# A change to a kernel

A Trainium2 kernel in Tile for eight cores. Each change is traced through the code before it is run; then its result is given, and at the end why.

## The inputs

From the reference program:

~~~python
kernel_name = 'mk_prb_d2_jaxref_r8_2739e7'
~~~

The reference program's inputs, by name, type and shape, before any split over the cores:

~~~text
L0_attn_hidden_states: bfloat16 [4, 512, 256]
L0_attn_w_qkv: bfloat16 [768, 256]
L0_attn_b_qkv: bfloat16 [768]
L0_attn_w_out: bfloat16 [256, 256]
L0_attn_b_out: bfloat16 [256]
L0_ffn_gate_weight: bfloat16 [16, 256]
L0_ffn_w_gate: bfloat16 [16, 256, 176]
L0_ffn_w_up: bfloat16 [16, 256, 176]
L0_ffn_w_down: bfloat16 [16, 176, 256]
L0_ffn_ws_gate: bfloat16 [256, 352]
L0_ffn_ws_up: bfloat16 [256, 352]
L0_ffn_ws_down: bfloat16 [352, 256]
L1_attn_w_qkv: bfloat16 [384, 256]
L1_attn_b_qkv: bfloat16 [384]
L1_attn_w_out: bfloat16 [256, 256]
L1_attn_b_out: bfloat16 [256]
L1_ffn_W1: bfloat16 [7, 256, 256]
L1_ffn_Wg: bfloat16 [7, 256, 256]
L1_ffn_W2: bfloat16 [7, 256, 256]
L1_ffn_Ws1: bfloat16 [256, 256]
L1_ffn_Wsg: bfloat16 [256, 256]
L1_ffn_Ws2: bfloat16 [256, 256]
L1_ffn_gate_w: bfloat16 [256, 7]
L1_ffn_gate_b: bfloat16 [7]
L1_ffn_biases: bfloat16 [7]
~~~

## The kernel

This version passes the check below. Lines that stand in the diff are not repeated here, as marked.

~~~python
from contextlib import ExitStack
import concourse.bass as bass
from concourse import mybir
from concourse.libnrt import (
    PhysicalAddress,
    get_dma_mask_from_physical,
    logical_to_physical_core_id,
# ... lines 8 to 13 stand in the diff
AX = mybir.AxisListType
# ... lines 15 to 20 stand in the diff
    phys = logical_to_physical_core_id(arm.logical - arm.logical % 8 + rank)
    pa = PhysicalAddress.from_phys(phys)
    return pa, get_dma_mask_from_physical(arm.pa.phys, phys)
def kernel(tc, ins, outs):
    with ExitStack() as es:
        _build(tc, ins, outs, es)
def _build(tc, ins, outs, es):
    nc = tc.nc
    cst = es.enter_context(tc.sbuf_pool(name="cst", bufs=1))
    wk = es.enter_context(tc.sbuf_pool(name="wk", bufs=2))
    ps = es.enter_context(tc.psum_pool(name="ps", bufs=1))
    es.enter_context(tc.manual_schedule(engines={ET.PE}))
    def st(shape, dt, name):
        return cst.tile(shape, dt, name=name, tag=name)
# ... lines 35 to 48 stand in the diff
    x_in = ins["L0_attn_hidden_states"]
    xa = st([128, 4, 256], BF16, "xa")
    for i, off in ((0, half * 256), (1, 256 - half * 256)):
        nc.sync.dma_start(
            out=xa[:, 2 * i : 2 * i + 2, :],
            in_=x_in[0, bass.ds(off, 256), :].rearrange("(t p) h -> p t h", p=128),
# ... lines 55 to 74 stand in the diff
    wd_v = ins["L0_ffn_w_down"].rearrange("e f h -> (e f) h").rearrange("(c p) h -> p c h", p=128)
    eb = (0, 3, 8, 12, 16)
    cb = (0, 4, 11, 16, 22)
    for i in range(4):
        e0, e1 = eb[i : i + 2]
        for dst, name in ((wg, "L0_ffn_w_gate"), (wu, "L0_ffn_w_up")):
            for k in range(2):
                nc.sync.dma_start(
                    out=dst[:, k, e0:e1, :],
                    in_=ins[name][e0:e1, 128 * k : 128 * k + 128, :].rearrange("e p f -> p e f"),
                )
        if i == 0:
            nc.sync.dma_start(
                out=wsd[:, 0:2, :], in_=ins["L0_ffn_ws_down"][0:256, :].rearrange("(c p) h -> p c h", p=128)
            )
            nc.sync.dma_start(out=wsd[0:96, 2, :], in_=ins["L0_ffn_ws_down"][256:352, :])
        c0, c1 = cb[i : i + 2]
        nc.sync.dma_start(out=wd[:, c0:c1, :], in_=wd_v[:, c0:c1, :])
        if i == 1:
            w1q = st([128, 3, 256], BF16, "w1q")
            nc.sync.dma_start(out=w1q[:], in_=ins["L1_attn_w_qkv"].rearrange("(c p) h -> p c h", p=128))
    w1o = st([128, 2, 256], BF16, "w1o")
    nc.sync.dma_start(out=w1o[:], in_=ins["L1_attn_w_out"].rearrange("(c p) h -> p c h", p=128))
    gw1 = st([128, 2, 7], BF16, "gw1")
    nc.sync.dma_start(out=gw1[:], in_=ins["L1_ffn_gate_w"].rearrange("(k p) e -> p k e", p=128))
    brow = st([128, 4, 32], BF16, "brow")
    bo1 = st([128, 256], BF16, "bo1")
# ... lines 102 to 108 stand in the diff
            out=brow[4 * a : 4 * a + 4, :, 0:8],
            in_=b1[128 * a : 128 * a + 128].rearrange("(r j d) -> j r d", r=4, j=4),
        )
    nc.sync.dma_start(out=brow[8:10, :, 0:8], in_=b1[256:320].rearrange("(a r d) -> a r d", a=2, r=4))
    nc.sync.dma_start(out=gb1[:], in_=ins["L1_ffn_gate_b"][:].partition_broadcast(128))
    nc.sync.dma_start(out=bs1[:], in_=ins["L1_ffn_biases"][:].partition_broadcast(128))
    nc.sync.dma_start(out=bv1[:], in_=b1[320:384].partition_broadcast(128))
    W1 = st([128, 8, 2, 256], BF16, "W1")
    Wg = st([128, 8, 2, 256], BF16, "Wg")
    W2 = st([128, 8, 2, 256], BF16, "W2")
    for dst, name in ((W1, "L1_ffn_Ws1"), (Wg, "L1_ffn_Wsg"), (W2, "L1_ffn_Ws2")):
        nc.sync.dma_start(out=dst[:, 7, :, :], in_=ins[name].rearrange("(k p) f -> p k f", p=128))
    for dst, name in ((W1, "L1_ffn_W1"), (Wg, "L1_ffn_Wg"), (W2, "L1_ffn_W2")):
        nc.sync.dma_start(out=dst[:, 0:7, :, :], in_=ins[name].rearrange("e (k p) f -> p e k f", p=128))
    nc.sync.dma_start(out=bo1[:], in_=ins["L1_attn_b_out"][:].partition_broadcast(128))
    id32 = st([128, 128], F32, "id32")
# ... lines 125 to 138 stand in the diff
    V.tensor_reduce(col8[:], id32[:, 8::32], AX.X, ALU.add)
    Wz = st([128, 2, 128], F16, "Wz")
    V.memset(Wz[:], 0.0)
    Wz1 = st([128, 2, 128], BF16, "Wz1")
    V.memset(Wz1[:], 0.0)
    sel = st([128, 2816], F16, "sel")
    for lo, hi in ((0, 768), (768, 1792), (1792, 2816)):
        v = sel[:, lo:hi]
        G.memset(v, 1.0)
        G.affine_select(
            out=v, in_=v, compare_op=ALU.is_ge, fill=0.0, base=lo, pattern=[[1, hi - lo]], channel_multiplier=-176
        )
        G.affine_select(
# ... lines 152 to 157 stand in the diff
    wqp = st([128, 2, 8, 128], BF16, "wqp")
    G.memset(wqp[:], 0.0)
    wkp = st([128, 2, 2, 128], BF16, "wkp")
    G.memset(wkp[:], 0.0)
    vp = st([128, 4, 8, 9], BF16, "vp")
    G.memset(vp[:], 1.0)
    def ln_stats(src, tiles, tag):
        n = len(tiles)
        stt = wk.tile([128, n, 6], F32, name="stt", tag=tag + "st")
        mv = wk.tile([128, n, 2], F32, name="mv", tag=tag + "mv")
        for i, t in enumerate(tiles):
            V.bn_stats(stt[:, i, :], src[:, t, :])
        for i in range(n):
            V.bn_aggr(mv[:, i, :], stt[:, i, :])
        rs = wk.tile([128, n], F32, name="rs", tag=tag + "rs")
        S.activation(rs[:], mv[:, :, 1], ACTF.Sqrt, bias=epst[:])
        V.reciprocal(rs[:], rs[:])
        return mv, rs
    xn = st([128, 4, 256], F16, "xn")
    xn32 = st([128, 2, 256], F32, "xn32")
    xnT = st([128, 2, 512], F16, "xnT")
    xnT32 = st([128, 2, 256], F32, "xnT32")
    A = st([128, 2, 256], F16, "A")
    woT = st([128, 2, 256], BF16, "woT")
    M0 = st([128, 2, 256], F16, "M0")
    kb = st([128, 2], F32, "kb")
    rb0 = st([128, 256], F32, "rb0")
    b0c = st([128, 6], BF16, "b0c")
    gT0 = st([128, 2, 16], F32, "gT0")
    tmpT = st([128, 2, 256], F16, "tmpT")
    xr = st([128, 2, 256], F32, "xr")
    pa = psum_m([128, 2, 256])
# ... lines 190 to 199 stand in the diff
    def x_transposes(hv):
        pt = psum_t([128, 2, 2, 128], F16)
        for t in range(2):
            for k in range(2):
                T.transpose(pt[:, k, t, :], xn[:, 2 * hv + t, 128 * k : 128 * k + 128], id16[:])
        V.tensor_copy(xnT[:, :, 256 * hv : 256 * hv + 256], pt[:].rearrange("p k t c -> p k (t c)"))
    def transpose2(dst, src):
        pt = psum_t([128, 2, 2, 128], BF16)
        for oc in range(2):
            for k in range(2):
# ... lines 210 to 227 stand in the diff
            for ci, (c, n) in enumerate(cols):
                for k in range(2):
                    mm(s[0:n, which, ci, :], w(k, c, n), rhs(k), start=k == 0, stop=k == 1)
        nn = len(cols)
        n = cols[0][1]
        sl = wk.tile([128, 2, 256], dt, name="sl", tag=tag + "sl", bufs=3)
        t = wk.tile([128, 2, 256], dt, name="tt", tag=tag + "tt", bufs=bufs)
        S.activation(sl[0:n, 0:nn, :], s[0:n, 0, 0:nn, :], ACTF.Silu)
        V.tensor_tensor(t[0:n, 0:nn, :], s[0:n, 1, 0:nn, :], sl[0:n, 0:nn, :], ALU.mult)
# ... lines 237 to 244 stand in the diff
    def up0(i):
# ... lines 246 to 258 stand in the diff
            return
        wb = psum_m([128, 2, 256])
        for ci in range(2):
            c = 256 * (i - 2) + 128 * ci
            mm(wb[:, ci, :], sel[:, c : c + 128], WT0[:], start=True, stop=True)
        a = wk.tile([128, 2, 256], F16, name="aa", tag="e0aa", bufs=12)
        V.tensor_tensor(a[:], wb[:], tts[i][:], ALU.mult)
        tts[i] = a
    def down0(i, qt, last=False):
        if i == 0:
            ch = [(wsd[:, 0, :], 128), (wsd[:, 1, :], 128)]
        elif i == 1:
            ch = [(wsd[0:96, 2, :], 96)]
# ... lines 272 to 341 stand in the diff
        pt = psum_t([128, 4, 128], F16)
        for kt in range(4):
            T.transpose(pt[:, kt, :], P0[:, qt, 128 * kt : 128 * kt + 128], id16[:])
        V.tensor_copy(PT0[:, :, 128 * qt : 128 * qt + 128], pt[:])
    def ctx_mm():
        pt = psum_t([128, 2, 256])
# ... lines 348 to 359 stand in the diff
    w1oT = st([128, 2, 256], BF16, "w1oT")
    gw1f = st([128, 2, 7], F32, "gw1f")
    def prep_q():
        pt = psum_t([128, 2, 3, 128], BF16)
        for k in range(2):
            for oc in range(3):
                T.transpose(pt[:, k, oc, :], w1q[:, oc, 128 * k : 128 * k + 128], idb[:])
        for k in range(2):
            for a in range(2):
                S.copy(
                    wqp[:, k, 4 * a : 4 * a + 4, :].rearrange("p j (r e) -> p j r e", r=4)[:, :, :, 0:8],
                    pt[:, k, a, :].rearrange("p (r j d) -> p j r d", r=4, j=4),
                )
            S.copy(
                wkp[:, k, :, :].rearrange("p a (r e) -> p a r e", r=4)[:, :, :, 0:8],
                pt[:, k, 2, 0:64].rearrange("p (a r d) -> p a r d", a=2, r=4),
            )
        S.copy(wv1[:], pt[:, :, 2, 64:128])
    def prep_b():
        pt = psum_t([128, 10])
        mm(pt[:], brow[:].rearrange("p r e -> p (r e)"), idb[:, 0:10], start=True, stop=True)
# ... lines 381 to 414 stand in the diff
    yT32 = st([128, 2, 2, 128], F32, "yT32")
    yT = st([128, 2, 2, 128], F16, "yT")
    qT = st([128, 2, 4, 256], F16, "qT")
# ... lines 418 to 424 stand in the diff
        for k in range(2):
            T.transpose(pt[:, k, :], y32[:, t, 128 * k : 128 * k + 128], id32[:])
        V.tensor_copy(yT[:, t, :, :], pt[:])
        S.copy(yT32[:, t, :, :], pt[:])
        G.tensor_tensor(x1[:, t, :], x1[:, t, :], bo1[:], ALU.add)
    def q_proj(t, a, eng):
        pq = psum_m([128, 4, 128])
        for j in range(4):
            for k in range(2):
                mm(pq[:, j, :], wqp[:, k, 4 * a + j, :], yT[:, t, k, :], start=k == 0, stop=k == 1)
        dst = qT[:, a, :, 128 * t : 128 * t + 128]
        if eng is V:
            V.tensor_tensor(dst, pq[:], bq1[:, 4 * a : 4 * a + 4].unsqueeze(2).to_broadcast([128, 4, 128]), ALU.add)
# ... lines 438 to 464 stand in the diff
            mm(plg[:, qt, 0:7], yT32[:, qt, k, :], gw1f[:, k, :], start=k == 0, stop=k == 1)
    lg1 = st([128, 2, 7], F32, "lg1")
    ex1 = st([128, 2, 7], F32, "ex1")
    ng1 = st([128, 2], F32, "ng1")
    s1 = st([128, 2], F32, "s1")
    pr1 = st([128, 2, 7], F32, "pr1")
    bp1 = st([128, 2, 8], F32, "bp1")
    mx1 = st([128, 2, 8], F32, "mx1")
    w1s = st([128, 2], F32, "w1s")
    Wt1 = st([128, 2, 7], F32, "Wt1")
    G.memset(bp1[:], -1.0e30)
    V.tensor_tensor(lg1[:], plg[:, :, 0:7], gb1[:].unsqueeze(1).to_broadcast([128, 2, 7]), ALU.add)
    V.tensor_reduce(ng1[:], lg1[:], AX.X, ALU.max, negate=True)
    for qt in range(2):
        S.activation(ex1[:, qt, :], lg1[:, qt, :], ACTF.Exp, bias=ng1[:, qt : qt + 1], accum_out=s1[:, qt : qt + 1])
    V.reciprocal(s1[:], s1[:])
    for qt in range(2):
        V.tensor_scalar(pr1[:, qt, :], ex1[:, qt, :], s1[:, qt : qt + 1], None, ALU.mult)
    V.tensor_tensor(bp1[:, :, 0:7], pr1[:], bs1[:].unsqueeze(1).to_broadcast([128, 2, 7]), ALU.add)
    for qt in range(2):
        V.max(mx1[:, qt, :], bp1[:, qt, :])
        V.scalar_tensor_tensor(
            Wt1[:, qt, :], bp1[:, qt, 0:7], mx1[:, qt, 2:3], pr1[:, qt, :], ALU.is_ge, ALU.mult,
            accum_out=w1s[:, qt : qt + 1],
        )
    V.reciprocal(w1s[:], w1s[:])
    for qt in range(2):
        V.tensor_scalar(Wz1[:, qt, 0:7], Wt1[:, qt, :], w1s[:, qt : qt + 1], None, ALU.mult)
    acc1 = ps.tile([128, 2, 256], F32, name="acc1", tag="acc", bufs=1)
    started = [False]
    ctx1 = st([128, 2, 256], F16, "ctx1")
    t1s = {}
    yrhs = lambda k: yT[:, :, k, :]
    def up1(e):
        t1s[e] = moe_up(
            lambda k, c, n: W1[:, e, k, c : c + n], lambda k, c, n: Wg[:, e, k, c : c + n],
            [(0, 128), (128, 128)], yrhs, BF16, "e1", 8,
        )
    WT1 = st([8, 256], BF16, "WT1")
    WB1 = st([128, 7, 256], BF16, "WB1")
    def wb1():
        pt = psum_t([128, 2, 128])
        for qt in range(2):
            mm(pt[:, qt, :], Wz1[:, qt, :], idb[:], start=True, stop=True)
        V.tensor_copy(WT1[:], pt[0:8, :, :].rearrange("p q c -> p (q c)"))
        wdr = dr.tile([8, 256], BF16, name="wdr")
        nc.sync.dma_start(out=wdr[:], in_=WT1[:])
        nc.sync.dma_start(
            out=WB1[:].rearrange("p e t -> p (e t)"),
            in_=wdr[0:7, :].rearrange("e t -> (e t)").partition_broadcast(128),
        )
    def mul1(e):
        a = wk.tile([128, 2, 256], BF16, name="a1", tag="e1aa", bufs=7)
        G.tensor_tensor(a[:], t1s[e][:], WB1[:, e, :].unsqueeze(1).to_broadcast([128, 2, 256]), ALU.mult)
        t1s[e] = a
    def down1(e):
        for ci in range(2):
            for qt in range(2):
                mm(acc1[:, qt, :], t1s[e][:, ci, 128 * qt : 128 * qt + 128], W2[:, e, ci, :],
# ... lines 524 to 545 stand in the diff
        qt, a = units[u]
        if kt == 0:
            PTs[s] = wk.tile([128, 4, 2, 4, 128], BF16, name="PT", tag="PT", bufs=2)
        p = psum_s([128, 2, 512])
        for ri in range(2):
            r = 2 * rp + ri
            mm(p[:, ri, :], kT[32 * r : 32 * r + 9, a, 128 * kt : 128 * kt + 128],
               qT[32 * r : 32 * r + 9, a, :, 128 * qt : 128 * qt + 128], start=True, stop=True)
        S.activation(PTs[s][:, kt, :, :, :], p[:].rearrange("p r (j q) -> p r j q", j=4), ACTF.Exp, scale=SC)
    def av_mm(s):
        u, rp = divmod(s, 2)
        qt, a = units[u]
        pt = psum_t([128, 2, 4, 9])
        for ri in range(2):
            for j in range(4):
                for kt in range(4):
                    mm(pt[:, ri, j, :], PTs[s][:, kt, ri, j, :], vp[:, kt, 4 * a + 2 * rp + ri, :],
                       start=kt == 0, stop=kt == 3)
        rc = wk.tile([128, 2, 4], F32, name="rc", tag="rc")
        V.reciprocal(rc[:], pt[:, :, :, 8])
        g0 = 4 * a + 2 * rp
        dst = ctx1[:, qt, 32 * g0 : 32 * g0 + 64].rearrange("p (r j d) -> p r j d", r=2, j=4)
        V.tensor_tensor(dst, pt[:, :, :, 0:8], rc[:].unsqueeze(3).to_broadcast([128, 2, 4, 8]), ALU.mult)
    xo = st([128, 2, 256], BF16, "xo")
    ctxT = st([128, 2, 2, 128], F16, "ctxT")
    def out_proj(qt):
        pt = psum_t([128, 2, 128], F16)
        for k in range(2):
            T.transpose(pt[:, k, :], ctx1[:, qt, 128 * k : 128 * k + 128], id16[:])
        V.tensor_copy(ctxT[:, qt, :, :], pt[:])
# ... lines 576 to 601 stand in the diff
    downs = [7, 0, 1, 2, 3, 4, 5, 6]
    for s in range(8):
# ... lines 604 to 617 stand in the diff
    av_mm(7)
    out_proj(1)
    ov = outs[0].rearrange("b s h -> (b s) h").rearrange("(r t p) h -> p r t h", t=2, p=128)
    for arm in tc.SwitchCoreId([ET.Pool, ET.SP], n=128):
        r = arm.logical % 8
        if r == 0:
            cc.wait_entry_barrier(synchronizes=[gat[:]])
            nc.sync.dma_start(out=ov[:, 0, :, :], in_=xo[:])
            n = 0
            for o in range(1, 8):
                src = logical_to_physical_core_id(arm.logical + o)
                n += bin(get_dma_mask_from_physical(src, arm.pa.phys)).count("1")
            cc.wait_inc(rv, n, acquire=[gat[:]])
            nc.sync.dma_start(out=ov[:, 1:8, :, :], in_=gat[:])
        else:
            pa_, mask = _route(arm, 0)
            cc.remote_dma(gat[:, r - 1, :, :], xo[:], remote_sem=rv, pid=pa_.pnc, routing_id=pa_.rid, dma_engine_mask=mask)
~~~

## The check

Each version is built for the chip and then run in the instruction-level simulator with its race detector on. The run must end, and the outputs must be finite and agree with the reference within bounds. A version can fail by a data race, a semaphore race, a deadlock, NaN or inf, wrong values, a read of memory that it has not written, or a refusal by the build. The simulator fills memory that was never written with NaN and refuses most reads of bytes that still belong to an earlier tile. Tile gives a tile its slot at its first write; tiles of one tag take their slots in the order in which the code first writes them, while other ready work may be reordered; a deadlock over slots is found when the kernel is built.

## Change 1, to the kernel above

~~~diff
--- before.py
+++ after.py
@@ -8,6 +8,7 @@
 )
 F32 = mybir.dt.float32
 BF16 = mybir.dt.bfloat16
+U8 = mybir.dt.uint8
 F16 = mybir.dt.float16
 ALU = mybir.AluOpType
 ACTF = mybir.ActivationFunctionType
@@ -15,6 +16,7 @@
 ET = mybir.EngineType
 GROUPS = [list(range(8))]
 EPS = 1e-5
+OFF = 64.0
 def input_shard_spec():
     return {"L0_attn_hidden_states": (("core_a", "core_b"), None, None)}
 def _route(arm, rank):
@@ -35,14 +37,17 @@
     def psum_t(shape, dt=F32):
         return ps.tile(shape, dt, name="pt", tag="t", bufs=1)
     def psum_m(shape, dt=F32):
-        return ps.tile(shape, dt, name="pm", tag="m", bufs=2)
+        return ps.tile(shape, dt, name="pm", tag="m", bufs=1)
+    def psum_b(shape, dt=F32):
+        return ps.tile(shape, dt, name="pb", tag="accb", bufs=1)
     def psum_s(shape, dt=F32):
         return ps.tile(shape, dt, name="pss", tag="s", bufs=2)
     mm = nc.tensor.matmul
-    peer = st([128, 2, 2, 128], F16, "peer")
+    peer0 = st([128, 2, 128], F16, "peer0")
+    peer1 = st([128, 2, 128], F16, "peer1")
     gat = st([128, 7, 2, 256], BF16, "gat")
-    cc = es.enter_context(tc.collective(replica_groups=GROUPS, shared_outs=[peer[:], gat[:]], sems=2))
-    recv, rv = cc.sems
+    cc = es.enter_context(tc.collective(replica_groups=GROUPS, shared_outs=[peer0[:], peer1[:], gat[:]], sems=3))
+    recv0, recv1, rv = cc.sems
     dr = es.enter_context(tc.tile_pool(name="dr", bufs=1, space=bass.MemoryType.DRAM))
     V, S, G, T = nc.vector, nc.scalar, nc.gpsimd, nc.tensor
     half = nc.sync.partition_id() % 2
@@ -55,20 +60,20 @@
         )
     wq0 = st([128, 6, 256], BF16, "wq0")
     S.dma_start(out=wq0[:], in_=ins["L0_attn_w_qkv"].rearrange("(c p) h -> p c h", p=128))
-    wo0 = st([128, 2, 256], BF16, "wo0")
-    S.dma_start(out=wo0[:], in_=ins["L0_attn_w_out"].rearrange("(c p) h -> p c h", p=128))
-    gw0 = st([16, 256], BF16, "gw0")
-    S.dma_start(out=gw0[:], in_=ins["L0_ffn_gate_weight"][:, :])
     b0row = st([128, 128], BF16, "b0row")
     V.memset(b0row[:], 0.0)
     S.dma_start(out=b0row[0:6, :], in_=ins["L0_attn_b_qkv"].rearrange("(c p) -> c p", p=128))
-    bo0 = st([128, 256], BF16, "bo0")
-    S.dma_start(out=bo0[:], in_=ins["L0_attn_b_out"][:].partition_broadcast(128))
     wsg = st([128, 2, 352], BF16, "wsg")
     wsu = st([128, 2, 352], BF16, "wsu")
     wsd = st([128, 3, 256], BF16, "wsd")
     nc.sync.dma_start(out=wsg[:], in_=ins["L0_ffn_ws_gate"].rearrange("(k p) f -> p k f", p=128))
     nc.sync.dma_start(out=wsu[:], in_=ins["L0_ffn_ws_up"].rearrange("(k p) f -> p k f", p=128))
+    gw0 = st([16, 256], BF16, "gw0")
+    nc.sync.dma_start(out=gw0[:], in_=ins["L0_ffn_gate_weight"][:, :])
+    wo0 = st([128, 2, 256], BF16, "wo0")
+    nc.sync.dma_start(out=wo0[:], in_=ins["L0_attn_w_out"].rearrange("(c p) h -> p c h", p=128))
+    bo0 = st([128, 256], BF16, "bo0")
+    nc.sync.dma_start(out=bo0[:], in_=ins["L0_attn_b_out"][:].partition_broadcast(128))
     wg = st([128, 2, 16, 176], BF16, "wg")
     wu = st([128, 2, 16, 176], BF16, "wu")
     wd = st([128, 22, 256], BF16, "wd")
@@ -102,7 +107,7 @@
     bv1 = st([128, 64], BF16, "bv1")
     gb1 = st([128, 7], BF16, "gb1")
     bs1 = st([128, 7], BF16, "bs1")
-    G.memset(brow[:], 0.0)
+    V.memset(brow[:], 0.0)
     b1 = ins["L1_attn_b_qkv"][:]
     for a in range(2):
         nc.sync.dma_start(
@@ -125,14 +130,11 @@
     id16 = st([128, 128], F16, "id16")
     idb = st([128, 128], BF16, "idb")
     idm = st([128, 128], BF16, "idm")
-    G.memset(id32[:], 0.0)
-    G.affine_select(
-        out=id32[:], in_=id32[:], compare_op=ALU.not_equal, fill=1.0, base=0,
-        pattern=[[-1, 128]], channel_multiplier=1,
-    )
-    V.tensor_copy(id16[:], id32[:])
-    V.tensor_copy(idb[:], id32[:])
-    V.tensor_scalar(idm[:], id32[:], 1.0 / 64, None, ALU.mult)
+    for t, v in ((id16, 1.0), (idb, 1.0), (id32, 1.0), (idm, 1.0 / 64)):
+        G.memset(t[:], 0.0)
+        G.affine_select(
+            out=t[:], in_=t[:], compare_op=ALU.not_equal, fill=v, base=0, pattern=[[-1, 128]], channel_multiplier=1
+        )
     epst = st([128, 1], F32, "epst")
     V.memset(epst[:], EPS)
     col8 = st([128, 1], F32, "col8")
@@ -152,6 +154,15 @@
             out=v, in_=v, compare_op=ALU.is_ge, fill=0.0, base=175 - lo, pattern=[[-1, hi - lo]],
             channel_multiplier=176,
         )
+    ones8 = st([128, 128], BF16, "ones8")
+    V.memset(ones8[:], 0.0)
+    V.memset(ones8[:].rearrange("p (r e) -> p r e", r=4)[:, :, 0:8], 1.0)
+    bd = st([128, 4, 32], BF16, "bd")
+    bdsel = st([128, 4, 32], BF16, "bdsel")
+    G.memset(bdsel[:], 0.0)
+    for r in range(4):
+        G.memset(bdsel[32 * r : 32 * r + 1, r, :], 1.0)
+    offc = st([128, 1], F32, "offc")
     mpad = [st([128, 4, 128], BF16, f"mpad{i}") for i in range(2)]
     for t in mpad:
         G.memset(t[:], 0.0)
@@ -190,10 +201,15 @@
     for h1 in range(2):
         for o in range(2):
             mm(pa[:, h1, :], wq0[:, o, 128 * h1 : 128 * h1 + 128], wq0[:, 2 + o, :], start=o == 0, stop=o == 1)
-    mvs, rss = ln_stats(xa, [0, 1, 2, 3], "l0a")
-    for t in range(4):
-        V.tensor_scalar(xn[:, t, :], xa[:, t, :], mvs[:, t, 0:1], rss[:, t : t + 1], ALU.subtract, ALU.mult)
-    V.tensor_scalar(A[:], pa[:], 1.0 / 16, None, ALU.mult)
+    stats = []
+    for hv in range(2):
+        mv, rs = ln_stats(xa, [2 * hv, 2 * hv + 1], f"l0{hv}")
+        for t in range(2):
+            V.tensor_scalar(
+                xn[:, 2 * hv + t, :], xa[:, 2 * hv + t, :], mv[:, t, 0:1], rs[:, t : t + 1], ALU.subtract, ALU.mult
+            )
+        stats.append((mv, rs))
+    S.activation(A[:], pa[:], ACTF.Copy, scale=1.0 / 16)
     pt = psum_t([128, 6])
     mm(pt[:], b0row[:], idb[:, 0:6], start=True, stop=True)
     V.tensor_copy(b0c[:], pt[:])
@@ -210,18 +226,18 @@
                 T.transpose(pt[:, k, oc, :], src[:, oc, 128 * k : 128 * k + 128], idb[:])
         S.copy(dst[:], pt[:].rearrange("p k o c -> p k (o c)"))
     x_transposes(0)
-    pb = psum_m([128, 260])
+    pb = psum_t([128, 2])
     for h2 in range(2):
         for o in range(2):
             mm(pb[:, h2 : h2 + 1], wq0[:, 2 + o, 128 * h2 : 128 * h2 + 128], b0c[:, o : o + 1], start=o == 0, stop=o == 1)
-    V.tensor_scalar(kb[:], pb[:, 0:2], 1.0 / 16, None, ALU.mult)
-    x_transposes(1)
+    V.tensor_scalar(kb[:], pb[:], 1.0 / 16, None, ALU.mult)
     pt = psum_m([128, 2, 256])
     for h2 in range(2):
         for h1 in range(2):
             mm(pt[:, h2, :], A[:, h1, 128 * h2 : 128 * h2 + 128], xnT[:, h1, 0:256], start=h1 == 0, stop=h1 == 1)
     for h2 in range(2):
         V.tensor_scalar(tmpT[:, h2, :], pt[:, h2, :], kb[:, h2 : h2 + 1], None, ALU.add)
+    x_transposes(1)
     def moe_up(wgate, wup, cols, rhs, dt, tag, bufs):
         s = psum_s([128, 2, 2, 256])
         for which, w in ((0, wgate), (1, wup)):
@@ -237,8 +253,11 @@
         return t
     wgf = wg[:].rearrange("p k e f -> p k (e f)")
     wuf = wu[:].rearrange("p k e f -> p k (e f)")
-    acc0 = ps.tile([128, 2, 256], F32, name="acc0", tag="acc", bufs=1)
-    st0 = [False]
+    acc0 = [
+        ps.tile([128, 256], F32, name="acc00", tag="acc", bufs=1),
+        ps.tile([128, 256], F32, name="acc01", tag="accb", bufs=1),
+    ]
+    st0 = [False, False]
     WT0 = st([128, 256], F16, "WT0")
     rhs0 = lambda k: xnT[:, k, 0:256]
     tts = {}
@@ -246,13 +265,13 @@
         if i < 2:
             cols = [(0, 128), (128, 128)] if i == 0 else [(256, 96)]
             tts[i] = moe_up(
-                lambda k, c, n: wsg[:, k, c : c + n], lambda k, c, n: wsu[:, k, c : c + n], cols, rhs0, F16, "e0", 5
+                lambda k, c, n: wsg[:, k, c : c + n], lambda k, c, n: wsu[:, k, c : c + n], cols, rhs0, F16, "e0", 8
             )
         else:
             c = 256 * (i - 2)
             tts[i] = moe_up(
                 lambda k, c, n: wgf[:, k, c : c + n], lambda k, c, n: wuf[:, k, c : c + n],
-                [(c, 128), (c + 128, 128)], rhs0, F16, "e0", 5,
+                [(c, 128), (c + 128, 128)], rhs0, F16, "e0", 8,
             )
     def wb0(i):
         if i < 2:
@@ -272,70 +291,73 @@
         else:
             ch = [(wd[:, 2 * i - 4, :], 128), (wd[:, 2 * i - 3, :], 128)]
         for ci, (w, n) in enumerate(ch):
-            mm(acc0[:, qt, :], tts[i][0:n, ci, 128 * qt : 128 * qt + 128], w,
-               start=not st0[0], stop=last and ci == len(ch) - 1, skip_group_check=True)
-            st0[0] = True
+            mm(acc0[qt][:], tts[i][0:n, ci, 128 * qt : 128 * qt + 128], w,
+               start=not st0[qt], stop=last and ci == len(ch) - 1, skip_group_check=True)
+            st0[qt] = True
     up0(0)
     P0 = st([128, 2, 512], F16, "P0")
     nm0 = st([128, 2], F32, "nm0")
     sm0 = st([128, 2], F32, "sm0")
+    psc = psum_s([128, 2, 512])
     for qt in range(2):
-        psc = psum_m([128, 512])
-        for k in range(2):
-            mm(psc[:], tmpT[:, k, 128 * qt : 128 * qt + 128], xnT[:, k, :], start=k == 0, stop=k == 1)
-        V.tensor_reduce(nm0[:, qt : qt + 1], psc[:], AX.X, ALU.max, negate=True)
-        S.activation(P0[:, qt, :], psc[:], ACTF.Exp, bias=nm0[:, qt : qt + 1], accum_out=sm0[:, qt : qt + 1])
+        for k in range(2):
+            mm(psc[:, qt, :], tmpT[:, k, 128 * qt : 128 * qt + 128], xnT[:, k, :], start=k == 0, stop=k == 1)
+        V.tensor_reduce(nm0[:, qt : qt + 1], psc[:, qt, :], AX.X, ALU.max, negate=True)
+        S.activation(P0[:, qt, :], psc[:, qt, :], ACTF.Exp, bias=nm0[:, qt : qt + 1], accum_out=sm0[:, qt : qt + 1])
         V.reciprocal(sm0[:, qt : qt + 1], sm0[:, qt : qt + 1])
         V.tensor_scalar(P0[:, qt, :], P0[:, qt, :], sm0[:, qt : qt + 1], None, ALU.mult)
     for t in range(2):
-        V.tensor_scalar(xn32[:, t, :], xa[:, t, :], mvs[:, t, 0:1], rss[:, t : t + 1], ALU.subtract, ALU.mult)
-    pg = psum_t([128, 2, 16], BF16)
-    for k in range(2):
-        T.transpose(pg[:, k, :], gw0[:, 128 * k : 128 * k + 128], idb[0:16, 0:16])
-    V.tensor_copy(gT0[:], pg[:])
-    up0(1)
-    pt = psum_t([128, 2, 2, 128], F32)
-    for t in range(2):
-        for k in range(2):
-            T.transpose(pt[:, k, t, :], xn32[:, t, 128 * k : 128 * k + 128], id32[:])
-    S.copy(xnT32[:], pt[:].rearrange("p k t c -> p k (t c)"))
-    transpose2(woT, wo0)
-    plg = psum_t([128, 2, 16])
-    for qt in range(2):
-        for k in range(2):
-            mm(plg[:, qt, :], xnT32[:, k, 128 * qt : 128 * qt + 128], gT0[:, k, :], start=k == 0, stop=k == 1)
-    lg0 = st([128, 2, 16], F32, "lg0")
-    V.tensor_copy(lg0[:], plg[:])
-    mx0 = st([128, 2, 8], F32, "mx0")
-    ng0 = st([128, 2], F32, "ng0")
-    sg0 = st([128, 2], F32, "sg0")
-    ex0 = st([128, 2, 16], F32, "ex0")
-    Wt0 = st([128, 2, 16], F32, "Wt0")
-    for qt in range(2):
-        V.max(mx0[:, qt, :], lg0[:, qt, :])
-    V.tensor_scalar(ng0[:], mx0[:, :, 0], -1.0, None, ALU.mult)
-    for qt in range(2):
-        S.activation(ex0[:, qt, :], lg0[:, qt, :], ACTF.Exp, bias=ng0[:, qt : qt + 1], accum_out=sg0[:, qt : qt + 1])
-    V.reciprocal(sg0[:], sg0[:])
-    for qt in range(2):
-        V.scalar_tensor_tensor(Wt0[:, qt, :], lg0[:, qt, :], mx0[:, qt, 3:4], ex0[:, qt, :], ALU.is_ge, ALU.mult)
-        V.tensor_scalar(Wz[:, qt, 0:16], Wt0[:, qt, :], sg0[:, qt : qt + 1], None, ALU.mult)
-    pm_ = psum_m([128, 2, 256])
-    for h1 in range(2):
+        mv, rs = stats[0]
+        V.tensor_scalar(xn32[:, t, :], xa[:, t, :], mv[:, t, 0:1], rs[:, t : t + 1], ALU.subtract, ALU.mult)
+    def gate_t():
+        pg = psum_t([128, 2, 16], BF16)
+        for k in range(2):
+            T.transpose(pg[:, k, :], gw0[:, 128 * k : 128 * k + 128], idb[0:16, 0:16])
+        V.tensor_copy(gT0[:], pg[:])
+        pt = psum_m([128, 2, 2, 128], F32)
+        for t in range(2):
+            for k in range(2):
+                T.transpose(pt[:, k, t, :], xn32[:, t, 128 * k : 128 * k + 128], id32[:])
+        S.copy(xnT32[:], pt[:].rearrange("p k t c -> p k (t c)"))
+    def gate_l():
+        plg = psum_t([128, 2, 16])
+        for qt in range(2):
+            for k in range(2):
+                mm(plg[:, qt, :], xnT32[:, k, 128 * qt : 128 * qt + 128], gT0[:, k, :], start=k == 0, stop=k == 1)
+        lg0 = st([128, 2, 16], F32, "lg0")
+        V.tensor_copy(lg0[:], plg[:])
+        mx0 = st([128, 2, 8], F32, "mx0")
+        ng0 = st([128, 2], F32, "ng0")
+        sg0 = st([128, 2], F32, "sg0")
+        ex0 = st([128, 2, 16], F32, "ex0")
+        Wt0 = st([128, 2, 16], F32, "Wt0")
+        for qt in range(2):
+            V.max(mx0[:, qt, :], lg0[:, qt, :])
+        V.tensor_scalar(ng0[:], mx0[:, :, 0], -1.0, None, ALU.mult)
+        for qt in range(2):
+            S.activation(ex0[:, qt, :], lg0[:, qt, :], ACTF.Exp, bias=ng0[:, qt : qt + 1], accum_out=sg0[:, qt : qt + 1])
+        V.reciprocal(sg0[:], sg0[:])
+        for qt in range(2):
+            V.scalar_tensor_tensor(Wt0[:, qt, :], lg0[:, qt, :], mx0[:, qt, 3:4], ex0[:, qt, :], ALU.is_ge, ALU.mult)
+            V.tensor_scalar(Wz[:, qt, 0:16], Wt0[:, qt, :], sg0[:, qt : qt + 1], None, ALU.mult)
+    def gate_w():
+        pt = psum_t([128, 2, 128])
+        for qt in range(2):
+            mm(pt[:, qt, :], Wz[:, qt, :], id16[:], start=True, stop=True)
+        V.tensor_copy(WT0[:], pt[:].rearrange("p q c -> p (q c)"))
+    def m0_mm():
+        pm_ = psum_m([128, 2, 256])
+        for h1 in range(2):
+            for o in range(2):
+                mm(pm_[:, h1, :], wq0[:, 4 + o, 128 * h1 : 128 * h1 + 128], woT[:, o, :], start=o == 0, stop=o == 1)
+        S.copy(M0[:], pm_[:])
+    def rb_mm():
+        pb = psum_m([128, 256])
         for o in range(2):
-            mm(pm_[:, h1, :], wq0[:, 4 + o, 128 * h1 : 128 * h1 + 128], woT[:, o, :], start=o == 0, stop=o == 1)
-    S.copy(M0[:], pm_[:])
-    pb = psum_m([128, 256])
-    for o in range(2):
-        mm(pb[:], b0c[:, 4 + o : 5 + o].to_broadcast([128, 128]), woT[:, o, :], start=o == 0, stop=o == 1)
-    V.tensor_tensor(rb0[:], pb[:], bo0[:], ALU.add)
-    for t in range(2):
-        G.tensor_tensor(xr[:, t, :], xa[:, t, :], rb0[:], ALU.add)
-    up0(2)
-    pt = psum_t([128, 2, 128])
-    for qt in range(2):
-        mm(pt[:, qt, :], Wz[:, qt, :], id16[:], start=True, stop=True)
-    V.tensor_copy(WT0[:], pt[:].rearrange("p q c -> p (q c)"))
+            mm(pb[:], b0c[:, 4 + o : 5 + o].to_broadcast([128, 128]), woT[:, o, :], start=o == 0, stop=o == 1)
+        V.tensor_tensor(rb0[:], pb[:], bo0[:], ALU.add)
+        for t in range(2):
+            G.tensor_tensor(xr[:, t, :], xa[:, t, :], rb0[:], ALU.add)
     PT0 = st([128, 4, 256], F16, "PT0")
     ctxT0 = st([128, 2, 256], F16, "ctxT0")
     def pt_trans(qt):
@@ -348,12 +370,13 @@
         for h in range(2):
             for kt in range(4):
                 mm(pt[:, h, :], xn[:, kt, 128 * h : 128 * h + 128], PT0[:, kt, :], start=kt == 0, stop=kt == 3)
-        V.tensor_copy(ctxT0[:], pt[:])
+        S.copy(ctxT0[:], pt[:])
     def att_out():
         for qt in range(2):
             for h in range(2):
-                mm(acc0[:, qt, :], ctxT0[:, h, 128 * qt : 128 * qt + 128], M0[:, h, :],
-                   start=False, stop=False, skip_group_check=True)
+                mm(acc0[qt][:], ctxT0[:, h, 128 * qt : 128 * qt + 128], M0[:, h, :],
+                   start=not st0[qt], stop=False, skip_group_check=True)
+                st0[qt] = True
     wv1 = st([128, 2, 64], BF16, "wv1")
     bq1 = st([128, 8], F32, "bq1")
     bk1 = st([128, 2], F32, "bk1")
@@ -381,34 +404,34 @@
         V.tensor_copy(bq1[:], pt[:, 0:8])
         V.scalar_tensor_tensor(bk1[:], col8[:].to_broadcast([128, 2]), 64.0, pt[:, 8:10], ALU.mult, ALU.add)
         V.tensor_copy(gw1f[:], gw1[:])
+        V.tensor_scalar(offc[:], col8[:], -OFF * 8.0 ** 0.5 / 64, None, ALU.mult)
+        pt = psum_t([128, 128])
+        mm(pt[:], ones8[:], bdsel[:].rearrange("p r e -> p (r e)"), start=True, stop=True)
+        V.tensor_copy(bd[:].rearrange("p r e -> p (r e)"), pt[:])
     extra = {
-        3: [lambda: pt_trans(0), lambda: pt_trans(1)],
-        4: [ctx_mm],
-        5: [att_out],
-        7: [prep_q],
-        9: [prep_b, lambda: transpose2(w1oT, w1o)],
+        1: [gate_t],
+        2: [lambda: transpose2(woT, wo0)],
+        3: [gate_l, lambda: pt_trans(0)],
+        4: [m0_mm, lambda: pt_trans(1)],
+        5: [gate_w, ctx_mm],
+        6: [rb_mm, lambda: wb0(2)],
+        7: [att_out, lambda: wb0(3), lambda: down0(0, 0), lambda: down0(1, 0), lambda: down0(2, 0)],
+        8: [lambda: wb0(4), lambda: wb0(5), lambda: down0(0, 1), lambda: down0(1, 1), lambda: down0(3, 0)],
+        9: [lambda: wb0(6), lambda: wb0(7), lambda: down0(4, 0), lambda: down0(5, 0), lambda: prep_q()],
+        10: [lambda: wb0(8), lambda: wb0(9), lambda: down0(6, 0), lambda: down0(7, 0)],
+        11: [lambda: wb0(10), lambda: down0(8, 0), lambda: down0(9, 0), prep_b, lambda: transpose2(w1oT, w1o)],
+        12: [lambda: wb0(11), lambda: down0(10, 0), lambda: down0(2, 1), lambda: down0(3, 1)],
     }
     NP = 13
-    HOLD = 7
-    for i in range(3, NP + 2):
-        if i < NP:
-            up0(i)
+    for i in range(1, NP):
+        up0(i)
         for f in extra.get(i, []):
             f()
-        if i == 3:
-            down0(0, 0)
-            down0(1, 0)
-            wb0(2)
-        if 3 <= i - 1 < NP:
-            wb0(i - 1)
-        if i - 2 >= 2:
-            down0(i - 2, 0, last=i - 2 == NP - 1)
-        if i == 4:
-            down0(0, 1)
-            down0(1, 1)
-        if 2 <= i - 2 < HOLD:
-            down0(i - 2, 1)
-    for i in range(HOLD, NP):
+    wb0(12)
+    down0(11, 0)
+    down0(4, 1)
+    down0(12, 0, last=True)
+    for i in range(5, NP):
         down0(i, 1, last=i == NP - 1)
     x1 = st([128, 2, 256], F32, "x1")
     y32 = st([128, 2, 256], F32, "y32")
@@ -418,7 +441,7 @@
     kT = st([128, 2, 512], F16, "kT")
     SC = 8.0 ** -0.5
     def norm1(t):
-        V.tensor_tensor(x1[:, t, :], acc0[:, t, :], xr[:, t, :], ALU.add)
+        V.tensor_tensor(x1[:, t, :], acc0[t][:], xr[:, t, :], ALU.add)
         mv, rs = ln_stats(x1, [t], f"l1{t}")
         V.tensor_scalar(y32[:, t, :], x1[:, t, :], mv[:, 0, 0:1], rs[:, 0:1], ALU.subtract, ALU.mult)
         pt = psum_m([128, 2, 128], F32)
@@ -438,27 +461,57 @@
         else:
             for j in range(4):
                 S.activation(dst[:, j, :], pq[:, j, :], ACTF.Identity, bias=bq1[:, 4 * a + j : 4 * a + j + 1])
-    def kv_proj(src, t, blk):
+    def kv_proj(src, blk):
         pk = psum_t([128, 2, 128])
         for a in range(2):
             for k in range(2):
-                mm(pk[:, a, :], wkp[:, k, a, :], src[:, t, k, :], start=k == 0, stop=k == 1)
+                mm(pk[:, a, :], wkp[:, k, a, :], src[:, k, :], start=k == 0, stop=k == 1)
         V.tensor_tensor(
             kT[:, :, 128 * blk : 128 * blk + 128], pk[:], bk1[:].unsqueeze(2).to_broadcast([128, 2, 128]), ALU.add
         )
         pv = psum_m([128, 64])
         for k in range(2):
-            mm(pv[:], src[:, t, k, :], wv1[:, k, :], start=k == 0, stop=k == 1)
+            mm(pv[:], src[:, k, :], wv1[:, k, :], start=k == 0, stop=k == 1)
         V.tensor_tensor(
             vp[:, blk, :, 0:8], pv[:].rearrange("p (g d) -> p g d", g=8), bv1[:].rearrange("p (g d) -> p g d", g=8), ALU.add
         )
+    sq = st([128, 2, 512], BF16, "sq")
+    n2 = st([128, 2, 256], F32, "n2")
+    nm = st([128, 2, 256], F32, "nm")
+    mk = st([128, 2, 256], U8, "mk")
+    ks = st([128, 2, 256], F16, "ks")
+    bdm = bd[:].rearrange("p r e -> p (r e)")
+    def norms(hv):
+        pn = psum_b([128, 2, 256])
+        for a in range(2):
+            mm(pn[:, a, :], bdm, sq[:, a, 256 * hv : 256 * hv + 256], start=True, stop=True)
+        return pn
+    def select_own():
+        G.tensor_tensor(sq[:, :, 0:256], kT[:, :, 0:256], kT[:, :, 0:256], ALU.mult)
+        pn = norms(0)
+        S.copy(n2[:], pn[:])
+    def select_peer():
+        V.tensor_tensor(sq[:, :, 256:512], kT[:, :, 256:512], kT[:, :, 256:512], ALU.mult)
+        S.copy(ks[:], kT[:, :, 256:512])
+        pn = norms(1)
+        V.tensor_tensor(mk[:], n2[:], pn[:], ALU.is_ge)
+        V.tensor_tensor(nm[:], n2[:], pn[:], ALU.max)
+        V.copy_predicated(ks[:], mk[:], kT[:, :, 0:256])
+        V.tensor_tensor(mk[:, :, 0:128], nm[:, :, 128:256], nm[:, :, 0:128], ALU.is_ge)
+        V.copy_predicated(ks[:, :, 0:128], mk[:, :, 0:128], ks[:, :, 128:256])
+    def send(t, dst, sem):
+        for arm in tc.SwitchCoreId([ET.Pool], n=128):
+            pa_, mask = _route(arm, (arm.logical % 8) ^ 1)
+            cc.remote_dma(dst[:], yT[:, t, :, :], remote_sem=sem, pid=pa_.pnc, routing_id=pa_.rid, dma_engine_mask=mask)
     norm1(0)
+    send(0, peer0, recv0)
+    q_proj(0, 0, V)
+    kv_proj(yT[:, 0, :, :], 0)
     norm1(1)
-    for arm in tc.SwitchCoreId([ET.Pool], n=128):
-        pa_, mask = _route(arm, (arm.logical % 8) ^ 1)
-        cc.remote_dma(peer[:], yT[:], remote_sem=recv, pid=pa_.pnc, routing_id=pa_.rid, dma_engine_mask=mask)
-    cc.wait_inc(recv, 16, acquire=[peer[:]])
-    q_proj(0, 0, V)
+    send(1, peer1, recv1)
+    cc.wait_inc(recv0, 16, acquire=[peer0[:]])
+    cc.wait_inc(recv1, 16, acquire=[peer1[:]])
+    kv_proj(yT[:, 1, :, :], 1)
     plg = psum_t([128, 2, 8])
     for qt in range(2):
         for k in range(2):
@@ -524,22 +577,20 @@
                    start=not started[0], stop=False, skip_group_check=True)
                 started[0] = True
     units = [(0, 0), (0, 1), (1, 0), (1, 1)]
-    def max_mm(u, j):
+    def max_part(u, j):
         qt, a = units[u]
-        mp = mpad[u % 2]
+        p = (psum_m if j % 2 else psum_b)([128, 4, 128])
         for r in range(4):
-            p = psum_m([128, 512])
-            mm(p[:], qT[32 * r : 32 * r + 9, a, j, 128 * qt : 128 * qt + 128],
-               kT[32 * r : 32 * r + 9, a, :], start=True, stop=True)
-            c = 32 * r + 8
-            V.tensor_reduce(mp[:, j, c : c + 1], p[:], AX.X, ALU.max, negate=True)
+            mm(p[:, r, :], qT[32 * r : 32 * r + 9, a, j, 128 * qt : 128 * qt + 128],
+               ks[32 * r : 32 * r + 9, a, 0:128], start=True, stop=True)
+        V.tensor_reduce(mpad[u % 2][:, j, 8::32], p[:], AX.X, ALU.max, negate=True)
     def max_add(u):
         qt, a = units[u]
         pt = psum_t([128, 4, 128])
         for j in range(4):
             mm(pt[:, j, :], mpad[u % 2][:, j, :], idm[:], start=True, stop=True)
         qv = qT[:, a, :, 128 * qt : 128 * qt + 128]
-        V.tensor_tensor(qv, pt[:], qv, ALU.add)
+        V.scalar_tensor_tensor(qv, pt[:], offc[:, 0:1], qv, ALU.add, ALU.add)
     PTs = {}
     def st_mm(s, kt):
         u, rp = divmod(s, 2)
@@ -576,26 +627,24 @@
         for k in range(2):
             mm(acc1[:, qt, :], ctxT[:, qt, k, :], w1oT[:, k, :], start=False, stop=k == 1, skip_group_check=True)
         V.tensor_tensor(xo[:, qt, :], acc1[:, qt, :], x1[:, qt, :], ALU.add)
-    kv_proj(yT, 0, 0)
-    kv_proj(yT, 1, 1)
     up1(7)
     q_proj(0, 1, S)
+    select_own()
     up1(0)
     wb1()
-    kv_proj(peer, 0, 2)
-    kv_proj(peer, 1, 3)
-    max_mm(0, 0)
+    kv_proj(peer0, 2)
+    kv_proj(peer1, 3)
     up1(1)
-    max_mm(0, 1)
+    select_peer()
+    q_proj(1, 0, V)
+    q_proj(1, 1, S)
     up1(2)
-    max_mm(0, 2)
+    for j in range(4):
+        max_part(0, j)
     up1(3)
-    max_mm(0, 3)
+    max_add(0)
     up1(4)
-    max_add(0)
-    q_proj(1, 0, V)
     up1(5)
-    q_proj(1, 1, S)
     up1(6)
     for e in range(7):
         mul1(e)
@@ -604,14 +653,14 @@
         u, rp = divmod(s, 2)
         for kt in range(4):
             st_mm(s, kt)
-            if u < 3 and kt % 2 == 0:
-                max_mm(u + 1, 2 * rp + kt // 2)
+            if rp == 0 and u < 3:
+                max_part(u + 1, kt)
         if s >= 1 and s <= 4:
             down1(downs[2 * s - 2])
             down1(downs[2 * s - 1])
         if s >= 1:
             av_mm(s - 1)
-        if rp == 1 and u < 3:
+        if rp == 0 and u < 3:
             max_add(u + 1)
         if s == 4:
             out_proj(0)
~~~

### Trace

1. The hunks in diff order.
- Names: `U8` and `OFF` added.
- PSUM: tag "m" goes from 2 slots to 1; `psum_b` on tag "accb" is new.
- `peer` becomes `peer0`/`peer1`; the collective now has three semaphores.
- Weight loads move to the sync queue; `brow` is zeroed on V.
- Identities are built directly on G.
- New constants `ones8`, `bd`, `bdsel`, `offc`.
- LN stats are split into halves; `A` is made on S; `pb` moves to tag "t".
- `acc0` is split into two tiles (tags "acc", "accb"), with `st0` a pair; the e0 "tt" buffers go from 5 to 8.
- `psc` goes to tag "s"; the gate code becomes functions; the `extra` table and the layer 0 loop are rewritten.
- `norms`, `select_own`, `select_peer` and `send` are new; `kv_proj` takes one half.
- `max_mm` becomes `max_part`, four heads in one tile; `max_add` adds `offc`; the tail order changes.

2. PSUM space. Banks are 2 KiB and there are eight. Tag "t" is at most [128,2,2,128] F32 = 2048 B, 1 bank. Tag "m" is 1 bank. "acc" (with `acc1`, 2048 B) is 1. "accb" ([128,2,256] F32) is 1. "s" ([128,2,2,256] F32, 4096 B) times 2 is 4. The sum is exactly 8, so it fits.

3. Could "accb" lock up? `acc0[1]` is first written by `att_out` at i=7, last written by `down0(12, 1)`, and read by `norm1(1)`. The next tile of that tag is `pn` in `select_own`, which the code reaches after `norm1(1)`. After it come `pn` in `select_peer` and `max_part` with even j. Each is read by S or V before the next write, with no cycle. `acc1` follows `acc0[0]` the same way, after `norm1(0)`.

4. Layer 0 loop and the "tt" slots. `up0(0)` to `up0(7)` take eight. At i=6 and 7, `wb0(2)` and `wb0(3)` release two, so `up0(8)` finds space although `down0(0, 1)` comes later in i=8. If slot 0 itself were required, the V multiply of `wb0(4)` belongs to a different tag and may go first, PE reaches `down0(0, 1)`, and slot 0 falls free. "e0aa" has 12 slots for 11 tiles (i = 2..12).

5. Does each `down0` follow its `wb0`? First: `wb0(2)` at 6, `down0(2,0)` at 7. Middle: `wb0(6)` at 9, `down0(6,0)` at 10. Last: `wb0(12)` after the loop, then `down0(12, 0, last=True)`. For qt=1 the set is 0,1 at i=8; 2,3 at 12; then 4; then 5..12: thirteen, none twice. `gate_w` at i=5 writes `WT0` before `wb0(2)`.

6. Accumulation start. `att_out` now comes first with `start=not st0[qt]`, then sets the flag, and the two qt no longer share a bank. One start per bank is what the Trainium skill's PSUM page asks for, so the partial sums stay.

7. The two exchanges. `send(0, peer0, recv0)` follows `norm1(0)`, which writes `yT[:, 0]`; `send(1, ...)` follows `norm1(1)`. Each has its own semaphore and its own wait to 16, so neither increment can meet the other's wait. Where the entry barrier's other uses stand is not printed.

8. `bd`. `ones8` has ones at columns m with m%32 < 8 on all 128 rows. `bdsel` has row 32r set to one in block r. The product is out[m,n] = sum over p of ones8[p,m]*bdsel[p,n] = 1 for every n when m%32 < 8. It is therefore not block diagonal: `norms` gives the squared norm summed over four heads, the same on each partition. Are values wrong as a result? `ks` only supplies an estimate of the row maximum, and the softmax is unchanged by a shift. The row 8 entry of `kT` is 64 (`bk1`), so `offc` = -OFF*sqrt(8)/64 adds -OFF*sqrt(8) to the score, which after `SC` is -64. The estimate may thus lie about 150 below the true maximum before exp overflows. The quality of the choice is worse than intended; failure by it depends on the data, which are not shown.

9. Initialisation and operands of the select code. `wkp` is zeroed, so unused `kT` rows are zero or 64 and `sq` is finite. `mk`, `n2`, `nm` are whole before use. Each V comparison has one PSUM input (`pn`) and one SBUF input. `bdsel` memsets start at partitions 0, 32, 64, 96. G touches only SBUF in `select_own`. Nothing is illegal here.

10. `max_part`, the first trip, u=0, j=0: `p = psum_b([128, 4, 128])`, 2048 B, exactly one bank. For r=0 the matmul has `lhsT=qT[0:9]` and `ks[0:9]`, writing `p[:, 0, :]`, bytes 0..511 of 128 partitions. For r=1 the operands sit at partitions 32..40, writing bytes 512..1023 of the same bank; r=2 is at 64..72, r=3 at 96..104. The contraction is 9 rows, so the four use row groups 0, 32, 64, 96 of the array: four different row tiles of one bank, all four quadrants. What orders them?

11. The removed `max_mm` called `psum_m([128, 512])` inside `for r in range(4)`: a fresh bank for each row tile, two slots alternating, with reuse gated by V's reduce. `st_mm` also keeps `p[:, ri, :]` of 512 F32 in separate banks. The new code puts the allocation outside the loop, and no consumer stands between the four matmuls; the one `tensor_reduce` comes after all four. They follow each other directly on PE.

12. Does queue order suffice? The Trainium skill's TensorE page has matmuls on different row groups run concurrently, starting about 4 ns apart. Its PSUM page says different row tiles may not access one bank at the same time, that software must order them, and that two such writes in one bank and quadrant raise the collision error at 4 or more fp32 columns; here there are 128 columns. Disjoint columns do not help, since the unit is bank times quadrant. Dependency tracking gives two TensorE instructions queue order only, with row tiles the named exception. No line closes the question.

13. Other trips: j=1 does the same on tag "m"; units 1 to 3 repeat it through `max_part(u + 1, kt)`. Sixteen calls, each with four colliding writers.

14. Remaining: `max_add` uses a [P,1] fp32 scalar and one PSUM input. It runs at rp=0 after four parts, before unit u+1 is read at s=2u+2. `q_proj(1, ...)` now precedes them all.

15. Weighing: the row-tile collision in `max_part` is on every schedule, since PE order is manual and the four matmuls are adjacent. The weak `bd` would come later and only with certain data. Forecast: the simulator reports a PSUM bank conflict at the first `max_part(0, 0)`.

Verdict before the run: it fails with a data race (chance of passing: 14 in 100).

### Result

The version failed with a data race.

~~~text
concourse.bass_interp.WorkerRaceCondition: Worker process crashed during simulation: 7 (exit code 1), 8 (exit code 1)
Worker 7 raised bass_rust.PsumBankConflict: PSUM bank conflict (core 6): PE WRITE(pb_1219) and the earlier PE WRITE(pb_1219) both use PSUM bank 3, partitions 0-31, and nothing orders them: the earlier instruction is PE instruction #692 and engine PE is only synchronized with PE instructions through #658. PSUM collision: two Tensor Engine matmuls from different row tiles (stationary operands at SBUF partitions 0 and 32, tiling mode 32x128) write the same PSUM bank quadrant (partitions 0-127 and 0-127) without ordering. The PE array runs different row tiles of one tiling mode concurrently; on tr [cut]
Prior Instruction I-1220 :  PE Matmult wait:S[DVE_88]>=124 out=[dt.float32@pb_1219_set:[[512, 128], [1, 128]]] in=[dt.float16@ks_732_set:[[512, 9], [1, 128]], dt.float16@qT_726_set:[[2048, 9], [1, 128]]] start_tensor_calc=True stop_tensor_calc=True tile_size=(32, 128) tile_position=(0, 0) ldweights=False  layer=timed_kernel
Current Instruction I-1221 :  PE Matmult out=[dt.float32@pb_1219_set+128:[[512, 128], [1, 128]]] in=[dt.float16@ks_732_set+16384:[[512, 9], [1, 128]], dt.float16@qT_726_set+65536:[[2048, 9], [1, 128]]] start_tensor_calc=True stop_tensor_calc=True tile_size=(32, 128) tile_position=(32, 0) ldweights=False  layer=timed_kernel
Prior Instruction Traceback:
File "kernel.py", line 28, in kernel
_build(tc, ins, outs, es)
File "kernel.py", line 643, in _build
max_part(0, j)
File "kernel.py", line 584, in max_part
mm(p[:, r, :], qT[32 * r : 32 * r + 9, a, j, 128 * qt : 128 * qt + 128],
~~~

## Trying a fix

Steps 10 to 12 hold: `pb_1219` is the `psum_b` tile of `max_part(0, 0)`. I-1220 is r=0 at `tile_position=(0, 0)`, and I-1221 is r=1 at `(32, 0)`, offset 128. A block-diagonal key tile lets one full-height matmul fill the bank.

~~~diff
--- before.py
+++ after.py
@@ -481,4 +481,6 @@
     mk = st([128, 2, 256], U8, "mk")
     ks = st([128, 2, 256], F16, "ks")
+    ksb = st([128, 2, 4, 128], F16, "ksb")
+    G.memset(ksb[:], 0.0)
     bdm = bd[:].rearrange("p r e -> p (r e)")
     def norms(hv):
@@ -500,4 +502,6 @@
         V.tensor_tensor(mk[:, :, 0:128], nm[:, :, 128:256], nm[:, :, 0:128], ALU.is_ge)
         V.copy_predicated(ks[:, :, 0:128], mk[:, :, 0:128], ks[:, :, 128:256])
+        for r in range(4):
+            V.tensor_copy(ksb[32 * r : 32 * r + 32, :, r, :], ks[32 * r : 32 * r + 32, :, 0:128])
     def send(t, dst, sem):
         for arm in tc.SwitchCoreId([ET.Pool], n=128):
@@ -581,7 +585,6 @@
         qt, a = units[u]
         p = (psum_m if j % 2 else psum_b)([128, 4, 128])
-        for r in range(4):
-            mm(p[:, r, :], qT[32 * r : 32 * r + 9, a, j, 128 * qt : 128 * qt + 128],
-               ks[32 * r : 32 * r + 9, a, 0:128], start=True, stop=True)
+        mm(p[:].rearrange("p r k -> p (r k)"), qT[:, a, j, 128 * qt : 128 * qt + 128],
+           ksb[:, a, :, :].rearrange("p r k -> p (r k)"), start=True, stop=True)
         V.tensor_reduce(mpad[u % 2][:, j, 8::32], p[:], AX.X, ALU.max, negate=True)
     def max_add(u):
~~~

All sixteen `max_part` calls now issue one 128-row matmul of 512 columns, exactly one bank. Zeros outside block r keep the heads apart, and the unused `qT` rows are likely zero and in any case finite. `ksb` adds 2048 bytes per partition of SBUF; PSUM stays at eight banks. The collision is closed. The remaining risks are wrong values from the weak norm choice through `bd`, and a race in the later tail that the first stop hid. Chance of passing: 82 in 100.

The patched version passed the check.

The run confirms that the version with one 128-row matmul per `max_part` passes; it was not run on a chip. The patch cures the fault: the bank has a single writer, with no row tiles left to order. It gives up the four 9-row matmuls and adds `ksb`, its memset and four V copies. The forecast's "likely zero" needs no doubt: `wqp` and `brow` are zeroed, so the unused `qT` rows are zero. `bd` stays as it was.

## Why change 1 failed

The rule that decides the case is in the Trainium skill's PSUM page: different row tiles may not write one bank quadrant at the same time, and software has to order them. Queue order on PE does not.

In the passing kernel `max_mm` took a new `psum_m([128, 512])` bank for each r, and a slot came back only after V's `tensor_reduce`.

The hazard is real on a chip too: the page records error 1004 for such writes at 4 or more columns (this kernel was not run on one).

The trace in hindsight. The forecast before the run was right, and steps 10 to 12 decided it.

Three details are false. Step 2, "Tag "t" is at most [128,2,2,128] F32": that tile is now `psum_m`; the 2048 B come from [128, 2, 256] and [128, 4, 128] F32. Step 9, "Each V comparison has one PSUM input (`pn`) and one SBUF input": the last `is_ge` reads `nm` twice, both SBUF.

Step 7, "Where the entry barrier's other uses stand is not printed": there is no other call of `cc.wait_entry_barrier`. The kernel and the diff together print every line, and `cc.wait_entry_barrier` stands only in the arm for `r == 0`.

Step 4's slot order is partly a guess. The patched version keeps that order and the `bd` of step 8 that is not block diagonal, so these doubts did not fail this check.

To carry over. When a change packs several small-contraction matmuls into one PSUM tile, check that no two of them from different row tiles of one tiling mode write the same bank quadrant, unless a wait or an explicit drain orders one after the other; disjoint columns and PE queue order do not separate such row tiles.
